# A change to a kernel

A Trainium2 kernel in raw Bass. Each change is traced through the code before it is run; then its result is given, and at the end why.

## The inputs

From the reference program:

~~~python
kernel_name = 'mk_flamingo_gated_d2_seqx_r2_84a324'
~~~

The reference program's inputs, by name, type and shape:

~~~text
x: float32 [8, 512, 512]
fside_BxSxS_0: float32 [8, 512, 512]
ctx_1024: float32 [8, 77, 512]
g_xattn: float32 [2]
g_ffn: float32 [2]
L0_xattn_Wq: float32 [512, 512]
L0_xattn_Wk: float32 [512, 512]
L0_xattn_Wv: float32 [512, 512]
L0_xattn_Wlq: float32 [512, 512]
L0_xattn_Wlk: float32 [512, 512]
L0_xattn_Wo: float32 [512, 512]
L0_xattn_bo: float32 [512]
L0_ffn_w1: float32 [2048, 512]
L0_ffn_conv_w: float32 [2048, 1, 3]
L0_ffn_conv_b: float32 [2048]
L0_ffn_w2: float32 [512, 2048]
L1_xattn_Wq: float32 [512, 512]
L1_xattn_bq: float32 [512]
L1_xattn_Wk: float32 [512, 512]
L1_xattn_bk: float32 [512]
L1_xattn_Wv: float32 [512, 512]
L1_xattn_bv: float32 [512]
L1_xattn_Wo: float32 [512, 512]
L1_xattn_bo: float32 [512]
L1_ffn_wf: float32 [512, 512]
L1_ffn_uf: float32 [512, 512]
L1_ffn_bf: float32 [512]
L1_ffn_wi: float32 [512, 512]
L1_ffn_ui: float32 [512, 512]
L1_ffn_bi: float32 [512]
L1_ffn_wc: float32 [512, 512]
L1_ffn_uc: float32 [512, 512]
L1_ffn_bc: float32 [512]
L1_ffn_wo: float32 [512, 512]
L1_ffn_uo: float32 [512, 512]
L1_ffn_bo: float32 [512]
L1_ffn_in_c: float32 [512]
~~~

## The kernel

This version passes the check below. Parts that the changes do not touch are left out, as marked.

~~~python
import concourse.bass as bass
from concourse import mybir
from contextlib import ExitStack
F32 = mybir.dt.float32
F32R = mybir.dt.float32r
BF16 = mybir.dt.bfloat16
FP16 = mybir.dt.float16
I8 = mybir.dt.int8
ALU = mybir.AluOpType
ACT = mybir.ActivationFunctionType
AX = mybir.AxisListType.X
P = 128
B = 8
S = 512
D = 512
T = S // P
C = D // P
H = 16
DH = D // H
HG = P // DH
G = 77
HID = 2048
HT = HID // P
# ... lines 24 to 27 left out
def f32(ap):
    return ap.bitcast(F32)
class Steps:
    def __init__(self, sem, turn, per, base=0):
        self.sem, self.turn, self.per, self.base, self.done = sem, turn, per, base, 0
# ... lines 33 to 39 left out
    def end(self):
        assert self.done == self.per, (self.done, self.per)
def start_at_one(eng, *sems):
    for sem in sems:
# ... lines 44 to 59 left out
    def sem(self, name):
        self.sems.append(self.nc.alloc_semaphore(f"{self.name}_{name}"))
        return self.sems[-1]
# ... lines 63 to 66 left out
def split3(nc, out, lhs, rhs, ks):
    terms = [(0, 0), (0, 1), (1, 0)]
    for i, k in enumerate(ks):
        for j, (a, b) in enumerate(terms):
            last = nc.tensor.matmul(out, lhs(a, k), rhs(b, k), start=(i == 0 and j == 0),
                                    stop=(i == len(ks) - 1 and j == len(terms) - 1))
    return last
# ... lines 74 to 96 left out
    def wait(self, eng, n=None):
        eng.wait_ge(self.lo_done, len(self.names) if n is None else n)
def context_pass(nc, ctx, Wlq, Wlk, Wk, Wv, bk, bv, w1, w2, wep_s, k1_s, v1_s, t1_s, t2_s, undo_s, next_wq, next_wk, x, f, WA, WB, XROW, FROW, ident, stored):
    N = B * G
    NT = -(-N // P)
    RING = 6
# ... lines 103 to 111 left out
    with Pass(nc, "ctx") as ps:
# ... lines 113 to 118 left out
        XT = [ps.sb(f"xt{h}", [P, C, N], F32R) for h in "hl"]
# ... lines 120 to 143 left out
        s_hi, s_lo, s_xt, s_xhi, s_xlo = (ps.sem(n) for n in ("hi", "lo", "xt", "xhi", "xlo"))
# ... lines 145 to 236 left out
        def _(pe):
# ... lines 238 to 265 left out
            for at, (kind, i) in enumerate(ORDER):
# ... lines 267 to 289 left out
                else:
                    c, half = i // 2, i % 2
# ... lines 292 to 302 left out
        def _(act):
            def high(name):
                act.wait_ge(s_w[name], 16)
                act.activation(W[name][0][:], stage[name], ACT.Copy).then_inc(s_hi, 1)
# ... lines 307 to 338 left out
            for kind, i in ORDER:
# ... lines 340 to 356 left out
                elif kind == "k":
                    c, half = i // 2, i % 2
# ... lines 359 to 486 left out
def attention_pass(nc, x, f, Wv, wep_s, o_s, W_QO, X, F, lead, ident, stored, s_store):
# ... lines 488 to 498 left out
    def own(kind, c, ahead=0):
# ... lines 500 to 554 left out
        kind, rel, turn = job
        return SEQUENCE.index((kind, here(turn) * C + rel))
    def former(job):
        at, turn = place(job), job[2]
# ... lines 559 to 563 left out
    with Pass(nc, "att") as ps:
# ... lines 565 to 567 left out
        XT = [ps.sb(f"xt{h}", [P, C, S], F32R) for h in "hl"]
        FT = [ps.sb(f"ft{h}", [P, C, S], F32R) for h in "hl"]
        QF = [ps.sb(f"raw{i}", [P, S]) for i in range(2)]
        WR = ps.sb("wr", [P, C, P])
        QT = [[ps.sb(f"q{h}{i}", [P, S], F32R) for i in range(C)] for h in "hl"]
        KT = [[ps.sb(f"k{h}{i}", [P, S], F32R) for i in range(C)] for h in "hl"]
# ... lines 574 to 582 left out
        pj_ps = [ps.ps(f"pj{i}", [P, 512]) for i in range(2)]
# ... lines 584 to 597 left out
        high = {n: ps.sem(f"high_{n}") for n in ("x", "f", "e", "k")}
# ... lines 599 to 725 left out
        def _(pe):
            def job(task, inner={}):
# ... lines 728 to 741 left out
                elif kind in ("q", "k"):
                    own = {"q": XT, "k": FT}[kind]
# ... lines 744 to 804 left out
            def for_maximum(turn, rel, m):
# ... lines 806 to 817 left out
                for r in range(2):
                    own = heads(2 * (m % 2) + r)
# ... lines 820 to 822 left out
            def first_rows(t):
# ... lines 824 to 831 left out
                own = slice(t * P, t * P + P)
# ... lines 833 to 862 left out
        def _(act):
            act.sem_inc(s_norm, T)
            def job(task):
# ... lines 866 to 881 left out
                elif kind in ("e", "k"):
                    wait_some(act, s_st, (n - 3) * T)
                    own = {"e": QT, "k": KT}[kind][0][c]
# ... lines 885 to 949 left out
        def _(dve):
            dve.sem_inc(s_dve, ROWS_N)
            dve.sem_inc(ln.s_var, 1)
            def job(task):
# ... lines 954 to 961 left out
                elif kind in ("e", "k"):
                    own = {"e": QT, "k": KT}[kind]
# ... lines 964 to 1034 left out
            def ahead():
# ... lines 1036 to 1048 left out
                dve.tensor_tensor(lead.BO[low, :], OT[low, :], f32(lead.BO[low, :]), ALU.subtract).then_inc(s_bolo, 1)
# ... lines 1050 to 1061 left out
            def following(i):
                if i == 1:
                    dve.wait_ge(s_nexthi, 1)
                    dve.tensor_tensor(W_QO[0][1][:], F[:], f32(W_QO[0][0][:]), ALU.subtract).then_inc(s_nextlo, 1)
                if i == 2:
                    dve.wait_ge(s_nexthi, 2)
                    dve.tensor_tensor(W_QO[1][1][:], f32(W_QO[1][1][:]), f32(W_QO[1][0][:]),
                                      ALU.subtract).then_inc(s_nextlo, 1)
# ... lines 1070 to 1077 left out
class Lead:
# ... lines 1079 to 1083 left out
        self.BO = tile("out_bias", [P, D], F32R)
# ... lines 1085 to 1091 left out
    def quantised_rows(self, dve, XN, me, first_factors_read=None, rows_read=None):
# ... lines 1093 to 1102 left out
        me.inc(dve.tensor_scalar(self.XQ[:], XN[:], ROUND, 127.0, ALU.subtract, ALU.min))
def row_broadcast(pe, out, columns, ident):
    for t in range(T):
        last = pe.matmul(out[:, t * P:t * P + P], columns[:, t:t + 1].broadcast_to([P, P]), ident,
                         start=True, stop=True)
    return last
def quantised_ffn_pass(nc, x, o_s, w1, w2, x2_s, next_wq, next_wo, WO, O, X, XN, lead, ident, heads_stored, s_store):
    GROUPS = HT // HG
    PAIRS = HT // 2
    with Pass(nc, "ffn") as ps:
        W1 = ps.sb("w1", [P, C, HID], BF16)
        W2 = ps.sb("w2", [P, HT, D], BF16)
        CW, CB, pick, BO, TG, TGX, undo = lead.CW, lead.CB, lead.pick, lead.BO, lead.TG, lead.TGX, lead.undo
# ... lines 1116 to 1124 left out
        QB = ps.sb("qb", [P, S])
        HS = [ps.sb(f"hs{i}", [P, HG, S + 2]) for i in range(2)]
        SS = ps.sb("ss", [P, HT, S])
        S8 = [ps.sb(f"s8{i}", [P, HG, S], I8) for i in range(2)]
        SQ = ps.sb("sq", [P, HT, S], BF16)
# ... lines 1130 to 1138 left out
        s_w1 = [ps.sem(f"w1load{i}") for i in range(GROUPS)]
# ... lines 1140 to 1142 left out
        s_xm, s_xr, s_xt, s_xqt, s_row1, s_row2, s_fb, s_qb = (
# ... lines 1144 to 1146 left out
        s_amT, s_scaled, s_quant, s_y, s_out = (ps.sem(n) for n in ("amT", "scaled", "quant", "y", "out"))
        ROWS_N = lead.ROWS_N
        RAW = W1[:].bitcast(F32).rearrange("p k n -> p (k n)")
        raw = [RAW[:, D * C * i:D * C * i + D * C].rearrange("p (k n) -> p k n", k=C) for i in range(2)]
        COLS_N = 5
        MAX_N = GROUPS + 1
# ... lines 1153 to 1158 stand in the diff
        def quarter(i):
            return slice(DH * i, DH * i + DH)
        def known(b, value):
            return isinstance(b, int) and b < value
        @block.sync
        def _(sp):
            sp.sem_inc(s_o, 16)
            sp.sem_inc(s_x, 16)
            def load_first(group):
                own = slice(HG * P * group, HG * P * group + HG * P)
                sp.dma_start(W1[:, :, own], w1.rearrange("p (k n) -> p k n", k=C)[:, :, own]).then_inc(s_w1[group], 16)
# ... lines 1170 to 1172 left out
            for group in range(1, GROUPS):
# ... lines 1174 to 1200 left out
            for i, next_w in enumerate((next_wq, next_wo)):
# ... lines 1202 to 1214 left out
        def _(pe):
            pe.sem_inc(s_x1, T)
            def attention_out(a, t):
                if t == 0:
                    pe.wait_ge(s_olo, a + 1)
                elif t == 1 and not known(a, 1):
                    if known(a, 2):
                        pe.wait_ge(s_fb, 1)
                    else:
                        pe.wait_ge(s_qb, a - 1)
# ... lines 1225 to 1228 left out
                for k in range(C):
                    own = slice(t * P, t * P + P)
                    pe.matmul(out, OH[:, k, own], WO[0][:, k, :], start=False, stop=False)
                    pe.matmul(out, OH[:, k, own], WO[1][:, k, :], start=False, stop=False)
                    last = pe.matmul(out, OL[:, k, own], WO[0][:, k, :], start=False, stop=(k == C - 1))
                last.then_inc(s_x1, 1)
            def transposed_rows(a, c, back):
                if c == 0:
                    pe.wait_ge(s_rows, a * ROWS_N + ROWS_N)
                if c >= 2:
                    pe.wait_ge(s_xqt, a * C + c - 1)
                elif back:
                    pe.wait_ge(s_out, (a - 2) * T + 2 + c)
                for t in range(T):
                    last = pe.transpose((b_ps, a_ps)[c % 2][:].bitcast(BF16)[:, t * P:t * P + P],
                                        XQ[:, t, c * P:c * P + P], identb[:])
                last.then_inc(s_xt, 1)
# ... lines 1246 to 1261 left out
            def convolution(b, group):
                if group or not known(b, 1):
                    pe.wait_ge(s_silu, (b * GROUPS + group) * HG)
# ... lines 1265 to 1279 left out
            def second_factors(b, front):
                pe.wait_ge(s_cols, b * COLS_N + COLS_N)
                if front:
                    pe.wait_ge(s_fb, b + 2)
# ... lines 1284 to 1289 stand in the diff
                elif t < 2:
                    if front:
                        pe.wait_ge(s_xadd, (b + 2) * T + t + 3)
                    elif t == 1:
                        pe.wait_ge(s_qb, b + 1)
                elif t == 2 or not front:
                    pe.wait_ge(s_out, b * T + t - 1)
                else:
                    pe.wait_ge(s_fb, b + 3)
# ... lines 1299 to 1305 stand in the diff
                if part[-1] == HT - 1:
                    last.then_inc(s_y, 1)
            for c in range(C):
                transposed_rows(0, c, False)
# ... lines 1310 to 1313 left out
            def turn(b, back, front):
# ... lines 1315 to 1334 left out
                if back:
                    second(b - 1, 0, front)
                hidden(b, 7)
                if back:
                    second(b - 1, 1, front)
                convolution(b, 3)
                if back:
                    second(b - 1, 2, front)
# ... lines 1343 to 1347 left out
                if back:
                    second(b - 1, 3, front, range(HT // 2))
                if front:
                    hidden(b + 1, 1)
                if back:
                    second(b - 1, 3, front, range(HT // 2, HT))
# ... lines 1354 to 1364 left out
        def _(act):
            act.sem_inc(s_ohi, 1)
            def high(a):
                act.wait_ge(s_o, a * 16 + 16)
                act.activation(OH[:], f32(OL[:]), ACT.Copy).then_inc(s_ohi, 1)
            def laid_out(a):
                if not known(a, 1):
                    act.wait_ge(s_h, a * PAIRS)
                for c in range(C):
                    act.wait_ge(s_xt, a * C + c + 1)
                    act.activation(XQT[:, c, :], (b_ps, a_ps)[c % 2][:].bitcast(BF16)[:, 0:S],
                                   ACT.Copy).then_inc(s_xqt, 1)
# ... lines 1377 to 1379 left out
                act.activation(FB[:], b_ps[:], ACT.Copy).then_inc(s_fb, 1)
            laid_out(0)
            high(1)
            def silu(b, group):
                act.wait_ge(s_conv, b * GROUPS + group + 1)
                if not known(b, 1):
                    act.wait_ge(s_scaled, (b - 1) * GROUPS + group + 1)
                for r in range(HG):
                    i = HG * group + r
                    act.activation(SS[:, i, :], c_ps[:, r, :], ACT.Silu, bias=CB[:, i:i + 1]).then_inc(s_silu, 1)
            def absolute(b, group):
                act.wait_ge(s_silu, (b * GROUPS + group) * HG + HG)
# ... lines 1392 to 1395 left out
                act.activation((AB if group else AM)[:], SS[:, HG * group:HG * group + HG, :], ACT.Abs).then_inc(s_abs, 1)
            def second_row(b):
                act.wait_ge(s_row2, b + 1)
                if not known(b, 1):
                    act.wait_ge(s_scaled, b * GROUPS)
                act.activation(QB[:], b_ps[:], ACT.Copy).then_inc(s_qb, 1)
            def whole(b, group):
                act.wait_ge(s_scaled, b * GROUPS + group + 1)
                if group == 0 and not known(b, 1):
                    act.wait_ge(s_y, b * T)
                act.activation(SQ[:, HG * group:HG * group + HG, :], S8[group % 2][:], ACT.Copy).then_inc(s_quant, 1)
            def handed_on(b, back):
                if back:
# ... lines 1409 to 1411 left out
                    act.activation(XR[:], XM[:], ACT.Copy).then_inc(s_xr, 1)
                    act.wait_ge(s_xr, b)
                act.wait_ge(s_rows, (b + 1) * ROWS_N)
                act.activation(XM[:], X[:], ACT.Copy).then_inc(s_xm, 1)
            def turn(b, back, front, after):
# ... lines 1417 to 1432 left out
                if after:
                    high(b + 2)
# ... lines 1435 to 1443 left out
                turn(i + FIRST, True, True, True)
            turn(LAST, True, True, False)
            turn(B - 1, True, False, False)
            second_row(B - 1)
# ... lines 1448 to 1454 stand in the diff
                act.wait_ge(s_nextw[i], 16)
                act.activation(weights[0][:], raw[i], ACT.Copy).then_inc(s_nexthi, 1)
        @block.vector
        def _(dve):
# ... lines 1459 to 1463 left out
            dve.tensor_reduce(diagonal[:], ident[:].rearrange("p (j q) -> p q j", j=HG), AX, ALU.add).then_inc(s_dg, 1)
            dve.wait_ge(s_dg, 1)
            dve.tensor_tensor(DG[:], diagonal[:].unsqueeze(1).broadcast_to([P, HT * 3, DH]),
                              CW[:].unsqueeze(2).broadcast_to([P, HT * 3, DH]), ALU.mult).then_inc(s_dg, 1)
            dve.tensor_scalar(undo[:, 1:2], undo[:, 1:2], TG[:, 0:1], None, ALU.mult).then_inc(s_undo2, 1)
            dve.wait_ge(s_undo2, 1)
            def row_tile(a, t, me):
# ... lines 1471 to 1473 left out
                dve.scalar_tensor_tensor(X[:, t, :], (a_ps, b_ps)[t % 2][:], TGX[:, 0:1], X[:, t, :],
                                         ALU.mult, ALU.add).then_inc(s_xadd, 1)
                dve.wait_ge(s_xadd, a * T + t + 1)
                ln.statistics(dve, t, me)
            def low_half(a):
                dve.wait_ge(s_ohi, a + 1)
                dve.tensor_tensor(OL[:], f32(OL[:]), f32(OH[:]), ALU.subtract).then_inc(s_olo, 1)
            def scaled(b, pair):
                group, half = pair // 2, pair % 2
                if pair == 0:
                    dve.wait_ge(s_fb, b + 1)
                dve.wait_ge(s_h, b * PAIRS + pair + 1)
                if group >= 2 or not known(b, 1):
                    dve.wait_ge(s_conv, b * GROUPS + group - 1)
                dve.tensor_tensor(HS[group % 2][:, 2 * half:2 * half + 2, 1:S + 1], h_ps[:],
                                  FB[:].unsqueeze(1).broadcast_to([P, 2, S]), ALU.mult).then_inc(s_hs, 1)
            def magnitude(b, group):
                dve.wait_ge(s_abs, b * GROUPS + group + 1)
# ... lines 1492 to 1494 left out
            def fold(b):
                dve.wait_ge(s_max, b * MAX_N + GROUPS - 1)
                dve.tensor_tensor(AM[:, 0:2, :], AM[:, 0:2, :], AM[:, 2:4, :], ALU.max).then_inc(s_max, 1)
                dve.wait_ge(s_max, b * MAX_N + GROUPS)
                dve.tensor_tensor(AM[:, 0, :], AM[:, 0, :], AM[:, 1, :], ALU.max).then_inc(s_max, 1)
                dve.wait_ge(s_max, b * MAX_N + GROUPS + 1)
                dve.sem_inc(s_am, 1)
            def token_maxima(b):
# ... lines 1503 to 1505 left out
                me.join(dve)
                if not known(b, 1):
                    dve.wait_ge(s_row2, b)
# ... lines 1509 to 1514 stand in the diff
                if group > 1 or not known(b, 1):
                    dve.wait_ge(s_quant, b * GROUPS + group - 1)
                dve.tensor_tensor(S8[group % 2][:], SS[:, HG * group:HG * group + HG, :],
                                  QB[:].unsqueeze(1).broadcast_to([P, HG, S]), ALU.mult).then_inc(s_scaled, 1)
            def out_rows(b, t):
                if t == 0:
                    dve.wait_ge(s_xr, b + 1)
                dve.wait_ge(s_y, b * T + t + 1)
                dve.scalar_tensor_tensor(XR[:, t, :], (a_ps, b_ps)[t % 2][:], F2[:, t:t + 1], XR[:, t, :],
                                         ALU.mult, ALU.add).then_inc(s_out, 1)
            def turn(b, back, front, after):
                rows = Steps(s_rows, b + 1, ROWS_N)
                if not back:
                    low_half(1)
                if back:
                    token_maxima(b - 1)
                scaled(b, 2)
                if back:
                    rounded(b - 1, 0)
                scaled(b, 3)
# ... lines 1535 to 1539 left out
                scaled(b, 4)
# ... lines 1541 to 1544 left out
                scaled(b, 5)
                magnitude(b, 1)
                if front:
                    row_tile(b + 1, 3, rows)
# ... lines 1549 to 1557 stand in the diff
                if front:
                    lead.quantised_rows(dve, XN, rows, (s_row1, b + 1), (s_xt, (b + 1) * C))
                    rows.end()
                if back:
# ... lines 1562 to 1568 left out
                if front:
                    scaled(b + 1, 0)
                if after:
                    low_half(b + 2)
                if front:
                    scaled(b + 1, 1)
                if back:
                    out_rows(b - 1, 3)
            scaled(0, 0)
            scaled(0, 1)
# ... lines 1579 to 1582 left out
                turn(i + FIRST, True, True, True)
            turn(LAST, True, True, False)
            turn(B - 1, True, False, False)
            token_maxima(B - 1)
# ... lines 1587 to 1593 stand in the diff
                out_rows(B - 1, i)
                dve.wait_ge(s_nexthi, i + 1)
                dve.tensor_tensor(weights[1][:], raw[i], f32(weights[0][:]), ALU.subtract).then_inc(s_nextlo, 1)
            for t in range(2, T):
                out_rows(B - 1, t)
def context_attention_pass(nc, x2_s, g, bq, bo, k1_s, v1_s, x3_s, next_w, WQ, WO, X, XN, NEXT, ident, rows_stored, s_store):
# ... lines 1600 to 1610 left out
    def jobs_of(turn, c):
        here = MIDDLE if not isinstance(turn, int) else turn
# ... lines 1613 to 1617 left out
    def place(turn, job):
        kind, i, b = job
        if isinstance(b, int):
# ... lines 1621 to 1629 left out
    with Pass(nc, "xat") as ps:
        W = {"q": WQ, "o": WO}
        BQ = ps.sb("bq", [P, C])
        BO = ps.sb("bo", [P, D])
        TG = ps.sb("tg", [P, 2])
        XR = ps.sb("xr", [P, T, D])
        XT = [ps.sb(f"xt{h}", [P, C, S], F32R) for h in "hl"]
        QT = ps.sb("qt", [P, C, S])
        AT = [ps.sb(f"at{h}", [P, C, S], F32R) for h in "hl"]
# ... lines 1639 to 1649 left out
        pj_ps = [ps.ps(f"pj{i}", [P, 512]) for i in range(2)]
# ... lines 1651 to 1655 left out
        s_k = [ps.sem(f"k{half}") for half in range(2)]
# ... lines 1657 to 1689 left out
        def _(sp):
            start_at_one(sp, s_store)
            sp.dma_start(BO[:], bo.partition_broadcast(P)).then_inc(s_cols, 16)
# ... lines 1693 to 1698 left out
            def load_keys(b, half):
                sp.dma_start(K[:, 2 * half:2 * half + 2, :],
                             k1_s[bass.ds(b, 1), :, 2 * half:2 * half + 2, :]
                             .rearrange("o p c n -> p (o c) n")).then_inc(s_k[half], 16)
# ... lines 1703 to 1910 left out
        def _(dve):
            dve.sem_inc(s_dve, ln.DVE_N)
            dve.sem_inc(ln.s_var, 1)
            def job(turn, task):
                kind, i, b = task
                src = bank(turn, task)
                if kind == "out":
                    dve.wait_ge(s_bo, b + 1)
                    dve.wait_ge(made["out"], b * C + i + 1)
                    dve.scalar_tensor_tensor(XR[:, i, :], src, TG[:, 1:2], XR[:, i, :],
                                             ALU.mult, ALU.add).then_inc(taken["out"], 1)
                elif kind != "q":
                    halves, high = {"x": (XT, s_xhi), "att": (AT, s_ahi)}[kind]
                    dve.wait_ge(high, b * C + i + 1)
                    dve.tensor_tensor(halves[1][:, i, :], src, f32(halves[0][:, i, :]),
                                      ALU.subtract).then_inc(taken[kind], 1)
            def minus_max(b, c):
# ... lines 1928 to 1932 left out
                dve.tensor_tensor(SM[c % 2][:], s_v4, MX[c % 2][:].unsqueeze(3).broadcast_to([P, HG, T, G]),
                                  ALU.add).then_inc(s_sub, 1)
            def sums(b, c):
# ... lines 1936 to 1938 left out
                dve.tensor_reduce(SU[c % 2][:], E[c % 2][:], AX, ALU.add).then_inc(s_sum, 1)
# ... lines 1940 to 1950 left out
            def next_low(n):
                dve.wait_ge(s_nexthi, n + 1)
                dve.tensor_tensor(NEXT[n][1][:], STAGE[:], f32(NEXT[n][0][:]), ALU.subtract).then_inc(s_nextlo, 1)
            def group(b, c):
# ... lines 1955 to 1965 left out
                at = (b - B + 2) * C + c if isinstance(b, int) else -1
                if 0 <= at < 6 and at % 2:
                    next_low(at // 2)
                if isinstance(b, int) and b == B - 1:
# ... lines 1970 to 1987 left out
def recurrence_pass(nc, x3_s, gates, wo, uo, bo, in_c, xt_s, WO, YC, XT, WX, X, XN, ident, rows_stored):
    with Pass(nc, "rec") as ps:
# ... lines 1990 to 1995 left out
        BO = ps.sb("bo", [P, D])
        XW = ps.sb("xw", [P, C, S])
        SW = ps.sb("sw", [P, C, D])
        C2 = ps.sb("c2", [P, C, S])
        CH = [ps.sb(f"c{h}", [P, C, S], F32R) for h in "hl"]
# ... lines 2001 to 2006 left out
        g_ps = [[ps.ps(f"g{n}{i}", [P, 512]) for n in range(3)] for i in range(2)]
        pj_ps = [ps.ps(f"pj{i}", [P, 512]) for i in range(2)]
        s_ones, s_cols, s_act0, s_dve0 = (ps.sem(n) for n in ("ones", "cols", "act0", "dve0"))
        ps.sems.append(rows_stored)
        ln = LayerNorm(ps, X, XN)
        s_wl = [ps.sem(f"wl{i}") for i in range(4)]
        s_whi, s_wlo = ps.sem("whi"), ps.sem("wlo")
# ... lines 2014 to 2020 stand in the diff
        whole_stages = [GA[:, 0:C, :], C2[:], XN[:], SW[:]]
        block = ps.block()
        def stage_of(i):
            return i % 2 if i < NG else i - NG + 2
        def load(eng, i):
            eng.dma_start(whole_stages[stage_of(i)], kxn(names[i][0])).then_inc(s_wl[stage_of(i)], 16)
        def high_half(act, i):
            if i == 0:
                act.wait_ge(rows_stored, (B - 1 + T) * 16 + 1)
            act.wait_ge(s_wl[stage_of(i)], 16 if i >= NG else 16 * (i // 2 + 1))
            act.activation(names[i][1][0][:], whole_stages[stage_of(i)], ACT.Copy, scale=names[i][2]).then_inc(s_whi, 1)
        def low_half(dve, i):
            dve.wait_ge(s_whi, i + 1)
            dve.scalar_tensor_tensor(names[i][1][1][:], whole_stages[stage_of(i)], names[i][2],
                                     f32(names[i][1][0][:]), ALU.mult, ALU.subtract).then_inc(s_wlo, 1)
        @block.sync
        def _(sp):
# ... lines 2038 to 2047 left out
            sp.dma_start(BO[:], bo.partition_broadcast(P)).then_inc(s_cols, 16)
            for i in range(2, NG):
                sp.wait_ge(s_wlo, i - 1)
                load(sp, i)
            def store(b):
                sp.wait_ge(s_xw, b * C + C)
                sp.dma_start(xt_s[bass.ds(b, 1), :, :].rearrange("o p n -> (o p) n"),
                             XW[:].rearrange("p c n -> p (c n)")).then_inc(s_store, 16)
# ... lines 2056 to 2060 left out
            load(sp, NG + 1)
            sp.wait_ge(s_pj, B * C)
            load(sp, NG)
# ... lines 2064 to 2072 left out
        def _(pe):
            def transposed_rows(a, c):
                pe.wait_ge(s_dve, (a + 1) * ln.DVE_N)
                if c == 0 and isinstance(a, int) and a == 1:
                    pe.wait_ge(s_b0, 1)
                if c >= 2 or not isinstance(a, int) or a:
                    pe.wait_ge(s_xw, a * C + c - 1)
                for t in range(T):
                    last = pe.transpose(pj_ps[c % 2][:, t * P:t * P + P], XN[:, t, c * P:c * P + P], ident[:])
                last.then_inc(s_pj, 1)
            for c in range(C):
                transposed_rows(0, c)
            def gate_part(m, n, part, alone):
                W, R = ((WX, XT), (WU, CH))[part]
                for k in range(C):
                    for i, (a, c) in enumerate(((0, 0), (0, 1), (1, 0))):
                        last = pe.matmul(g_ps[m % 2][n][:], W[n][a][:, k, m * P:m * P + P],
                                         R[c][:, k, :], start=(part == 0 and k == 0 and i == 0),
                                         stop=((part == 1 or alone) and k == C - 1 and i == 2))
                return last
            def first_state():
                pe.wait_ge(s_cc, 2)
                for n in range(3):
                    pe.wait_ge(s_wlo, 1 + n)
                    pe.wait_ge(s_lo, C)
                    if n == 2:
                        pe.wait_ge(s_u0row, 1)
                    for k in range(C):
                        for half in range(2):
                            last = pe.matmul(pj_ps[n % 2][0:2, :], CC[:, k, :], WU[n][half][:, k, :],
                                             start=(k == 0 and half == 0), stop=(k == C - 1 and half == 1))
                    last.then_inc(s_u0, 1)
                pe.wait_ge(s_ones, 1)
                pe.wait_ge(s_u0row, 3)
                for n in range(3):
                    for m in range(C):
                        last = pe.matmul(pj_ps[1][:, n * C + m:n * C + m + 1], U0[n][:, m * P:m * P + P],
# ... lines 2110 to 2130 stand in the diff
                        if m == C - 1 and more:
                            for c in ((0, 1), (2,), (3,))[n]:
                                transposed_rows(b + 1, c)
                        gate_part(m, n, 1, False).then_inc(s_g, 1)
            first_turn()
# ... lines 2136 to 2151 stand in the diff
            def rows_high(a):
                if not isinstance(a, int) or a:
                    act.wait_ge(s_store, 1 + a * 16)
                    act.wait_ge(s_lo, a * C)
                for c in range(C):
                    act.wait_ge(s_pj, a * C + c + 1)
                    act.activation(XW[:, c, :], pj_ps[c % 2][:], ACT.Copy).then_inc(s_xw, 1)
                    act.wait_ge(s_xw, a * C + c + 1)
                    act.activation(XT[0][:, c, :], XW[:, c, :], ACT.Copy).then_inc(s_hi, 1)
            rows_high(0)
            act.wait_ge(s_cols, 80)
            act.activation(CC[:, :, 0], C0[:], ACT.Copy, scale=2.0).then_inc(s_cc, 1)
            for n in range(2):
                act.mul(BG[n][:], BG[n][:], 0.5).then_inc(s_act0, 1)
            def gates_and_state(b, more):
# ... lines 2167 to 2172 stand in the diff
                            act.wait_ge(s_c2, b * C + C)
                        else:
                            act.wait_ge(s_c2, b * C + C + m)
# ... lines 2176 to 2181 stand in the diff
            for i in range(NG):
                high_half(act, i)
            for n in range(3):
                act.wait_ge(s_u0, n + 1)
                act.activation(U0[n], pj_ps[n % 2][0:2, :], ACT.Copy).then_inc(s_u0row, 1)
            act.wait_ge(s_b0, 1)
            gates_and_state(0, True)
            with act.Fori(0, B - 2) as i:
# ... lines 2190 to 2199 stand in the diff
            dve.sem_inc(ln.s_var, 1)
            def rows_low(a):
                for c in range(C):
                    dve.wait_ge(s_hi, a * C + c + 1)
                    dve.tensor_tensor(XT[1][:, c, :], XW[:, c, :], f32(XT[0][:, c, :]),
                                      ALU.subtract).then_inc(s_lo, 1)
            rows_low(0)
            dve.wait_ge(s_cc, 1)
            dve.scalar_tensor_tensor(CC[:, :, 1], C0[:], 2.0, f32(CC[:, :, 0]), ALU.mult, ALU.subtract).then_inc(s_cc, 1)
            for i in range(NG):
                low_half(dve, i)
            dve.wait_ge(s_wlo, NG)
            for c in range(C):
                dve.tensor_scalar(C2[:, c, :], C0[:, c:c + 1].broadcast_to([P, S]), 2.0, None,
                                  ALU.mult).then_inc(s_c2, 1)
            dve.wait_ge(s_act0, 2)
            dve.wait_ge(s_u0col, 1)
            for n in range(3):
                last = dve.scalar_tensor_tensor(B0[:, n, :], pj_ps[1][:, n * C:n * C + C], 0.5 if n < 2 else 1.0,
                                                BG[n][:], ALU.mult, ALU.add)
            last.then_inc(s_b0, 1)
            def turn(b, more):
                me = Steps(s_dve, b + 1, ln.DVE_N)
                for m in range(C):
                    if more and m == 1:
                        dve.wait_ge(s_x, (b + 2) * 16)
                        ln.moments(dve, me)
                    if more and m == 2:
                        dve.wait_ge(s_pj, b * C + C)
# ... lines 2229 to 2234 stand in the diff
                    dve.scalar_tensor_tensor(A2, GT[1], 1.0, GT[2], ALU.add, ALU.mult).then_inc(s_ig, 1)
# ... lines 2236 to 2253 stand in the diff
    ORDER = [B - 1] + list(range(B - 1))
    with Pass(nc, "out") as ps:
        TG = ps.sb("tg", [P, 2])
        X = [ps.sb(f"x{i}", [P, T, D]) for i in range(RING)]
        XW = [ps.sb(f"xw{i}", [P, C, S]) for i in range(RING)]
        XT = [[ps.sb(f"xt{h}{i}", [P, C, S], F32R) for h in "hl"] for i in range(2)]
# ... lines 2260 to 2262 left out
        s_xw = [ps.sem(f"xw{i}") for i in range(RING)]
        s_rows = [ps.sem(f"rows{i}") for i in range(RING)]
        s_store = [ps.sem(f"store{i}") for i in range(RING)]
        s_hi, s_lo, s_z, s_add, s_th, s_out = (ps.sem(n) for n in ("hi", "lo", "z", "add", "th", "out"))
        def rows(a, n):
            return a[ORDER[n]:ORDER[n] + 1, :, :].rearrange("o (t p) d -> p (o t) d", p=P)
        def halves(n):
            return XT[n % 2] if n else XT7
        block = ps.block()
        @block.sync
        def _(sp):
            def load_columns(n):
                if n > RING:
                    sp.wait_ge(s_lo, n - RING)
                sp.dma_start(XW[n % RING][:].rearrange("p c n -> p (c n)"),
                             xt_s[ORDER[n]:ORDER[n] + 1, :, :].rearrange("o p n -> (o p) n")
                             ).then_inc(s_xw[n % RING], 16)
# ... lines 2280 to 2290 left out
        def _(pe):
            for n in range(B):
                if n:
                    pe.wait_ge(s_lo, n)
                if n >= 2:
                    pe.wait_ge(s_add, n - 1)
                for t in range(T):
                    split3(nc, z_ps[n % 2][:, t, :], lambda h, k: halves(n)[h][:, k, t * P:t * P + P],
                           lambda h, k: WO[h][:, k, :], range(C)).then_inc(s_z, 1)
        @block.scalar
        def _(act):
            act.dma_start(TG[:], g.partition_broadcast(P)).then_inc(s_tg, 16)
            def high(n):
                r = n % RING
                act.wait_ge(s_xw[r], ((n - 1) // RING if r == 0 else n // RING) * 16 + 16)
                if n >= 3:
                    act.wait_ge(s_z, (n - 1) * T)
                if n >= 4:
                    act.wait_ge(s_lo, n - 2)
                act.activation(XT[n % 2][0][:], XW[r][:], ACT.Copy).then_inc(s_hi, 1)
# ... lines 2311 to 2336 left out
        def _(dve):
            def low(n):
                dve.wait_ge(s_hi, n)
                dve.tensor_tensor(XT[n % 2][1][:], XW[n % RING][:], f32(XT[n % 2][0][:]),
                                  ALU.subtract).then_inc(s_lo, 1)
            def finish(n, ts):
# ... lines 2343 to 2345 left out
                dve.scalar_tensor_tensor(X[r][:, ts, :], Z[n % 2][:, ts, :], TG[:, 1:2], X[r][:, ts, :],
                                         ALU.mult, ALU.add).then_inc(s_out, 1)
# ... lines 2348 to 2350 left out
            for n in range(B - 1):
# ... lines 2352 to 2354 left out
                dve.tensor_tensor(Z[n % 2][:], z_ps[n % 2][:], YC, ALU.add).then_inc(s_add, 1)
# ... lines 2356 to 2426 left out
~~~

## The check

Each version is built for the chip and then run in the instruction-level simulator with its race detector on. The run must end, and the outputs must be finite and agree with the reference within bounds. A version can fail by a data race, a semaphore race, a deadlock, NaN or inf, wrong values, a read of memory that it has not written, or a refusal by the build. The simulator fills memory that was never written with NaN and refuses most reads of bytes that still belong to an earlier tile.

## Change 1, to the kernel above

~~~diff
--- before.py
+++ after.py
@@ -1153,6 +1153,7 @@
         FIRST, LAST = 2, B - 2
         s_nextw = [ps.sem(f"nextw{i}") for i in range(2)]
         s_nexthi, s_nextlo, s_nextx, s_next = (ps.sem(n) for n in ("nexthi", "nextlo", "nextx", "next"))
+        s_half = ps.sem("half")
         block = ps.block()
         def batch_rows(a, b):
             return a[bass.ds(b, 1), :, :].rearrange("o (t p) d -> p (o t) d", p=P)
@@ -1284,6 +1285,8 @@
                 if not known(b, 1):
                     pe.wait_ge(s_out, b * T)
                 row_broadcast(pe, b_ps[:], Q2, ident[:]).then_inc(s_row2, 1)
+            def known_last(b):
+                return isinstance(b, int) and b == B - 1
             def second(b, t, front, part=range(HT)):
                 if part[0]:
                     pass
@@ -1299,7 +1302,9 @@
                 for i in part:
                     if t == 0 and i == 0 and known(b, 1):
                         pe.wait_ge(s_w2, 16)
-                    if t == 0 and i % HG == 0:
+                    if t == 0 and i == 0 and known_last(b):
+                        pe.wait_ge(s_half, 2)
+                    elif t == 0 and (i % HG == 0 or (i == 2 and known_last(b))):
                         pe.wait_ge(s_quant, b * GROUPS + i // HG + 1)
                     last = pe.matmul((a_ps, b_ps)[t % 2][:], SQ[:, i, t * P:t * P + P], W2[:, i, :],
                                      start=(i == 0), stop=(i == HT - 1))
@@ -1448,7 +1453,12 @@
             act.wait_ge(s_store, (B - 1) * T * 16)
             act.wait_ge(s_xm, B)
             act.activation(XR[:], XM[:], ACT.Copy).then_inc(s_xr, 1)
-            for group in range(GROUPS):
+            act.wait_ge(s_y, (B - 1) * T)
+            act.wait_ge(s_half, 1)
+            act.activation(SQ[:, 0:2, :], S8[0][:, 0:2, :], ACT.Copy).then_inc(s_half, 1)
+            act.wait_ge(s_scaled, (B - 1) * GROUPS + 1)
+            act.activation(SQ[:, 2:HG, :], S8[0][:, 2:HG, :], ACT.Copy).then_inc(s_quant, 1)
+            for group in range(1, GROUPS):
                 whole(B - 1, group)
             act.wait_ge(s_x1, B * T)
             for i, weights in enumerate((WO, O)):
@@ -1509,6 +1519,12 @@
                     dve.wait_ge(s_out, b * T)
                 quantising_columns(dve, me, A2, R2, Q2, F2, undo[:, 1:2])
                 me.end()
+            def rounded_half(half):
+                own = slice(2 * half, 2 * half + 2)
+                dve.wait_ge(s_qb, B)
+                dve.wait_ge(s_quant, (B - 1) * GROUPS)
+                dve.tensor_tensor(S8[0][:, own, :], SS[:, own, :], QB[:].unsqueeze(1).broadcast_to([P, 2, S]),
+                                  ALU.mult).then_inc(s_half if half == 0 else s_scaled, 1)
             def rounded(b, group):
                 if group == 0:
                     dve.wait_ge(s_qb, b + 1)
@@ -1549,9 +1565,9 @@
                     ln.aggregate(dve, rows)
                 if back:
                     rounded(b - 1, 3)
+                scaled(b, 6)
                 if front:
                     ln.scale(dve, b + 1, rows)
-                scaled(b, 6)
                 if front:
                     lead.row_maxima(dve, XN, rows)
                 scaled(b, 7)
@@ -1587,7 +1603,9 @@
             after = Steps(s_next, 0, ln.DVE_N)
             dve.wait_ge(s_nextx, 16)
             ln.moments(dve, after)
-            for group in range(GROUPS):
+            for half in range(2):
+                rounded_half(half)
+            for group in range(1, GROUPS):
                 rounded(B - 1, group)
             ln.scale(dve, B, after)
             for i, weights in enumerate((WO, O)):
@@ -2014,7 +2032,9 @@
         s_x, s_store, s_dve, s_pj, s_xw, s_hi, s_lo = (
             ps.sem(n) for n in ("x", "store", "dve", "pj", "xw", "hi", "lo"))
         s_g, s_gt, s_fc, s_ig, s_c2, s_chi, s_clo = (ps.sem(n) for n in ("g", "gt", "fc", "ig", "c2", "chi", "clo"))
-        s_yc, s_ycd = ps.sem("yc"), ps.sem("ycd")
+        s_yc, s_ycd, s_wx = ps.sem("yc"), ps.sem("ycd"), ps.sem("wx")
+        y_ps = pj_ps + g_ps[0][0:2]
+        LAST_C = WX[1]
         s_cc, s_u0, s_u0row, s_u0col, s_b0 = (ps.sem(n) for n in ("cc", "u0", "u0row", "u0col", "b0"))
         names = [(gates[n][1], WU[n], 0.5) for n in range(3)] + [(wo, WO, 1.0), (uo, WX[0], 0.5)]
         NW, NG = len(names), 3
@@ -2110,21 +2130,32 @@
                                          ones[:, 0:1], start=True, stop=True)
                 last.then_inc(s_u0col, 1)
             def first_turn():
-                pe.wait_ge(s_lo, C)
-                for m in range(C):
+                for k in range(C):
+                    pe.wait_ge(s_lo, k + 1)
+                    for n in range(3):
+                        for i, (a, c) in enumerate(((0, 0), (0, 1), (1, 0))):
+                            last = pe.matmul(g_ps[0][n][:], WX[n][a][:, k, 0:P], XT[c][:, k, :],
+                                             start=(k == 0 and i == 0), stop=(k == C - 1 and i == 2))
+                        if k == C - 1:
+                            last.then_inc(s_g, 1)
+                for m in range(1, C):
                     pe.wait_ge(s_gt, 1 + (3 * m - 3 if m >= 2 else 0))
                     for n in range(3):
+                        if m == C - 1:
+                            for c in ((), (0, 1), (2,))[n]:
+                                transposed_rows(1, c)
                         gate_part(m, n, 0, True).then_inc(s_g, 1)
                     if m == 1:
                         first_state()
-                for c in range(C):
-                    transposed_rows(1, c)
+                transposed_rows(1, C - 1)
             def turn(b, more):
                 pe.wait_ge(s_lo, b * C + C)
                 for m in range(C):
                     pe.wait_ge(s_gt, 1 + b * 12 + (3 * m - 3 if m >= 2 else 0))
                     for n in range(3):
-                        gate_part(m, n, 0, False)
+                        last = gate_part(m, n, 0, False)
+                        if m == C - 1 and not more:
+                            last.then_inc(s_wx, 1)
                     if m == 0:
                         pe.wait_ge(s_clo, b * C)
                     for n in range(3):
@@ -2136,16 +2167,20 @@
             with pe.Fori(0, B - 2) as i:
                 turn(i + 1, True)
             turn(B - 1, False)
-            pe.wait_ge(s_clo, B * C)
             pe.wait_ge(s_wlo, NW)
-            for t in range(T):
-                if t >= 2:
-                    pe.wait_ge(s_ycd, t - 1)
-                split3(nc, pj_ps[t % 2][:], lambda h, k: CH[h][:, k, t * P:t * P + P],
-                       lambda h, k: WX[0][h][:, k, :], range(C)).then_inc(s_yc, 1)
-        def state_high(act, turn, c):
+            pe.wait_ge(s_gt, 1 + (B - 1) * 12 + 9)
+            for k in range(C):
+                pe.wait_ge(s_clo, (B - 1) * C + k + 1)
+                for t in range(T):
+                    own = slice(t * P, t * P + P)
+                    for i, (a, c) in enumerate(((0, 0), (0, 1), (1, 0))):
+                        last = pe.matmul(y_ps[t][:], LAST_C[a][:, k, own], WX[0][c][:, k, :],
+                                         start=(k == 0 and i == 0), stop=(k == C - 1 and i == 2))
+                    if k == C - 1:
+                        last.then_inc(s_yc, 1)
+        def state_high(act, turn, c, into=CH):
             act.wait_ge(s_c2, turn * C + c + 1)
-            act.activation(CH[0][:, c, :], C2[:, c, :], ACT.Copy).then_inc(s_chi, 1)
+            act.activation(into[0][:, c, :], C2[:, c, :], ACT.Copy).then_inc(s_chi, 1)
         @block.scalar
         def _(act):
             start_at_one(act, s_gt)
@@ -2167,6 +2202,12 @@
                 for m in range(C):
                     if m == C - 1 and more:
                         rows_high(b + 1)
+                    elif m == C - 1:
+                        act.wait_ge(s_wx, 1)
+                        high_half(act, NG + 1)
+                        act.wait_ge(s_wx, 2)
+                        for c in range(C - 1):
+                            state_high(act, b + 1, c, LAST_C)
                     for n in range(3):
                         act.wait_ge(s_g, b * 12 + 3 * m + n + 1)
                         if m == 0:
@@ -2176,6 +2217,9 @@
                         bias = B0[:, n, m:m + 1] if isinstance(b, int) and b == 0 else BG[n][:, m:m + 1]
                         act.activation(GT[n], g_ps[m % 2][n][:], ACT.Tanh, bias=bias,
                                        scale=0.5 if n < 2 else 1.0).then_inc(s_gt, 1)
+                if not more:
+                    state_high(act, b + 1, C - 1, LAST_C)
+                    return
                 for c in range(C):
                     act.wait_ge(s_g, b * 12 + 12)
                     state_high(act, b + 1, c)
@@ -2190,10 +2234,9 @@
                 gates_and_state(i + 1, True)
             high_half(act, NG)
             gates_and_state(B - 1, False)
-            high_half(act, NG + 1)
-        def state_low(dve, turn, c):
+        def state_low(dve, turn, c, into=CH):
             dve.wait_ge(s_chi, turn * C + c + 1 - C)
-            dve.tensor_tensor(CH[1][:, c, :], C2[:, c, :], f32(CH[0][:, c, :]), ALU.subtract).then_inc(s_clo, 1)
+            dve.tensor_tensor(into[1][:, c, :], C2[:, c, :], f32(into[0][:, c, :]), ALU.subtract).then_inc(s_clo, 1)
         @block.vector
         def _(dve):
             dve.sem_inc(s_dve, ln.DVE_N)
@@ -2229,6 +2272,10 @@
                         ln.scale(dve, b + 1, me)
                     if more and m == 3:
                         rows_low(b + 1)
+                    if not more and m == 3:
+                        low_half(dve, NG + 1)
+                        for c in range(C - 1):
+                            state_low(dve, b + 1, c, LAST_C)
                     dve.wait_ge(s_gt, 1 + b * 12 + 3 * m + 1)
                     dve.scalar_tensor_tensor(A1, GT[0], 1.0, C2[:, m, :], ALU.add, ALU.mult).then_inc(s_fc, 1)
                     dve.wait_ge(s_gt, 1 + b * 12 + 3 * m + 3)
@@ -2236,18 +2283,19 @@
                     dve.wait_ge(s_ig, b * C + m + 1)
                     dve.wait_ge(s_fc, b * C + m + 1)
                     dve.scalar_tensor_tensor(C2[:, m, :], A1, 0.5, A2, ALU.mult, ALU.add).then_inc(s_c2, 1)
+                if not more:
+                    state_low(dve, b + 1, C - 1, LAST_C)
+                    return
                 for c in range(C):
                     state_low(dve, b + 1, c)
-                if more:
-                    me.end()
+                me.end()
             with dve.Fori(0, B - 1) as b:
                 turn(b, True)
             low_half(dve, NG)
             turn(B - 1, False)
-            low_half(dve, NG + 1)
             for t in range(T):
                 dve.wait_ge(s_yc, t + 1)
-                dve.tensor_tensor(YC[:, t, :], pj_ps[t % 2][:], BO[:], ALU.add).then_inc(s_ycd, 1)
+                dve.tensor_tensor(YC[:, t, :], y_ps[t][:], BO[:], ALU.add).then_inc(s_ycd, 1)
             dve.wait_ge(s_ycd, T)
 def output_pass(nc, x3_s, xt_s, g, WO, YC, XT7, out):
     RING = 3
~~~

### Trace

1. Hunks in order.
 - FFN: new semaphore `s_half`; helper `known_last`; `second` gets new waits at i=0 and i=2 for the last batch.
 - FFN ACT tail: group 0 of batch B-1 is split into two SQ copies (columns 0:2 and 2:4).
 - FFN DVE: `rounded_half` writes S8[0] in halves; `scaled(b, 6)` moves ahead of `ln.scale`; the tail uses the halves.
 - Recurrence: new `s_wx`; `y_ps` is four banks (pj0, pj1, g00, g10); `LAST_C = WX[1]`.
 - `first_turn`: m=0 becomes k-outer; transposes of row block 1 move into the m=3 loop.
 - `turn`: `s_wx` increments on the last batch.
 - Final product: k-outer over four banks, reading LAST_C.
 - ACT/DVE: `state_high`/`state_low` take `into`; `high_half`/`low_half` of NG+1 move inside the last turn.

2. `s_half`. DVE raises it to 1 with S8[0][:, 0:2]. ACT waits 1, copies SQ[:, 0:2] and raises it to 2. PE waits 2 at i=0. Half 1 raises `s_scaled` to (B-1)*4+1, ACT waits for exactly that, and its copy raises `s_quant` to (B-1)*4+1. PE waits for this at i=2. HG=4, so i=4, 8, 12 keep their waits. SQ reuse is covered by `act.wait_ge(s_y, (B - 1) * T)`, and S8[0] reuse by `s_quant` at (B-1)*4. The second increment of `s_half` follows the first through ACT's wait, so its values are unambiguous. Closed.

3. `scaled(b, 6)` earlier. It needs hidden(b,6) from PE and `s_conv` at b*4+2. Could PE need `ln.scale` before hidden(b,6)? The printed consumer of these rows, `transposed_rows`, waits for the full `s_rows` count, which comes from `quantised_rows`; that already followed scaled(b,6) and scaled(b,7). The PE lines around hidden(b,6) are left out; the printed part shows no cycle.

4. `s_wx` and WX reuse in the last turn. PE increments after `gate_part(3, n, 0, False)` for n=0,1,2. The Trainium skill's tensor engine page says MATMULs start and complete in program order, so `s_wx`>=1 means every read of WX[0] is over, and >=2 the same for WX[1]. ACT writes WX[0][0] after 1 and LAST_C[0] after 2. DVE writes the low halves after `s_whi`=5 and after `s_chi`, which follow those ACT instructions. The part-1 matmuls read WU and CH. Closed.

5. Counts of the last state. `s_c2` starts with C=4, so after m=c of turn B-1 it is B*4+c+1, which is what `state_high(act, B, c, LAST_C)` awaits. `s_chi` before it is (B-1)*4, and `state_low` awaits (B-1)*4+c+1. `s_clo` matches the PE wait (B-1)*4+k+1. ACT does c=0..2 before the m=3 gates, when DVE has only m=2 to finish, and GT of m=2 is already issued. No cycle appears.

6. Banks of the final product. `s_gt` at 1+(B-1)*12+9 covers the m=2 reads of g_ps[0]; m=3 uses g_ps[1]. The pj banks were read by rows_high(B-1), covered by `s_lo` at B*4. Each `y_ps[t]` holds one group with its own start at k=0. DVE reads bank t after `s_yc` t+1, when PE has no further write there. Closed.

7. `first_turn`, m=0. `s_lo` k+1 covers XT[0] and XT[1] of column k, because `rows_low` follows `s_hi`. Three banks, three starts, and `s_g` rises 1, 2, 3 in order at k=3. Closed.

8. `first_turn`, m=3, by hand. The tuple `((), (0, 1), (2,))[n]` gives this PE order: part 0 for n=0; transposed_rows(1,0) and (1,1); part 0 for n=1; transposed_rows(1,2); part 0 for n=2; then transposed_rows(1,3). Is there a deadlock? transposed_rows(1,0) needs `s_dve` 2*DVE_N, made by DVE before its m=2 gates; `s_xw` 3 is met already. transposed_rows(1,2) needs `s_xw` 5, made by ACT in rows_high(1) after its m=2 gates, whose `s_g` 7..9 are already issued. No cycle appears in the printed lines.

9. What does rows_high(1) write? For c=0 it waits `s_store`, `s_lo` 4 and `s_pj` 5, copies to XW, then does `act.activation(XT[0][:, c, :], XW[:, c, :], ACT.Copy)`. The destination is XT[0][:, 0, :], with no turn index: the same bytes that hold row block 0. `gate_part(m, n, 0, True)` has `W, R = ((WX, XT), (WU, CH))[part]`, so part 0 reads XT, with R[c][:, k, :] for k=0..3.

10. Does anything keep that write behind the reads? `s_pj` 5 comes from the transposes of transposed_rows(1,0), issued before part 0 for n=1 and n=2. Thus it proves only that n=0 and earlier reads are done. `s_lo` 4 is the old block's low half, long complete. `s_store` concerns the XW store. ACT runs `rows_high(b + 1)` before its m=3 waits on `s_g` 10..12, so those do not help. ACT then writes XT[0][:, 0, :] while PE still has 24 matmuls to run on XT.

11. Could PE be accidentally ahead? The part 0 for n=2 is issued only after transposed_rows(1,2), which waits `s_xw` 5, the increment of ACT's XW copy of c=0. ACT's next write to XT[0][:, 0, :] follows that same event, and n=2 reads XT[0][:, 0, :] first. The two are unordered and close in time. Column 1 behaves likewise: `s_pj` 6 is also available before n=1, so XT[0][:, 1, :] is overwritten without waiting for n=1 or n=2. DVE's rows_low(1) does the same to XT[1] after `s_hi` alone.

12. Comparison with `turn`: there the transposes stand in the second n loop, after all part-0 matmuls of m=3, and the loop between them reads CH. The old `first_turn` put them after every gate part. There `s_pj` did imply that XT had been read; here it no longer does.

13. Weighing. The FFN split, the WX[1] reuse and the final product close on printed waits. The transposes in `first_turn` leave ACT's and DVE's writes of XT unordered with PE's reads of XT for m=3, n=1 and n=2. No wait on any schedule covers them, so a race detector is expected to report it; wrong gate values would be a later consequence. The forecast is a data race on XT in the first turn of the recurrence.

Verdict before the run: it fails with a data race (chance of passing: 4 in 100).

### Result

The version failed with a data race.

~~~text
RaceCondition: Single-core race (core 0)
WRITE(weights_a_h) without proper synchronization with prior op READ(weights_a_h) which is PE instruction #10805, but this WRITE is only synchronized with PE instructions through #10798.
Prior Instruction I-12538 :  PE Matmult out=[dt.float32@rec_g11_set:[[512, 128], [1, 512]]] in=[dt.float32r@weights_a_h_set:[[2048, 128], [1, 512]], dt.float32r@row_weights1_l_set+384:[[2048, 128], [1, 128]]] start_tensor_calc=False stop_tensor_calc=False tile_size=(128, 128) tile_position=(0, 0) 
Current Instruction I-13342 : ACT Activation wait:S[rec_xw]>=5 out=[dt.float32r@weights_a_h_set:[[2048, 128], [1, 512]]] in=[dt.float32@rec_xw_set:[[2048, 128], [1, 512]], 0, 1, 0] func=ActivationFunctionType.Copy  update:S[rec_hi]++1
~~~

## Trying a fix

Steps 9 to 11 found it: `rec_xw` >= 5 is `rows_high(1)` at c=0, writing XT[0] (`weights_a_h`) while PE #10805 reads it into `rec_g11`, m=3, n=1; #10798 fits the `s_pj` 5 transpose. A repair must hold that write until `s_g` 12, keeping the early transposes.

~~~diff
--- before.py
+++ after.py
@@ -2192,4 +2192,6 @@
                     act.wait_ge(s_pj, a * C + c + 1)
                     act.activation(XW[:, c, :], pj_ps[c % 2][:], ACT.Copy).then_inc(s_xw, 1)
+                    if c == 0 and isinstance(a, int) and a == 1:
+                        act.wait_ge(s_g, 3 * C)
                     act.wait_ge(s_xw, a * C + c + 1)
                     act.activation(XT[0][:, c, :], XW[:, c, :], ACT.Copy).then_inc(s_hi, 1)
~~~

`s_g` 12 follows the last XT read of the first turn, and DVE's XT[1] writes follow through `s_hi`. The risk is a deadlock: `transposed_rows(1, 2)` needs `s_xw` 5 before the n=2 product, but ACT issues that XW copy ahead of the new wait. `transposed_rows(1, 3)` comes after `s_g` 12. Later turns already finish part 0 before transposing. A fault in the last turn could still have been hidden, though its printed waits close. Chance of passing: 88 in 100.

The patched version passed the check.

The run bears out the cause and reports no second fault. The "must" of the try was too strict: the write of a column needs only that column's last read in n=2, and `s_g` 12 is the first PE increment after that read. The patch cures it: every new XT write follows `s_g` 12, and the early transposes stay. It adds some order beyond that: the XW copies of columns 1 and 2 now also wait for `s_g` 12, losing their overlap with part 0 of n=2. The other hunks were not tested alone, and the patched version was not run on a chip.

## Why change 1 failed

Of the PE's own reads, a semaphore that the PE raises releases a buffer only for those the in-order PE queue places before that increment. Before the change every gate part of `first_turn` stood ahead of its transposes of block 1, so one wait on them covered XT too. The Trainium skill's architecture page calls unsynchronised concurrent access to one memory a real hazard, so a chip can feed new rows into the first turn's gates; not run.

The trace in hindsight. The forecast of a data race on XT was right. Steps 9 and 10 decided it and hold: XT has no turn index, and the transposes prove only the reads issued before them. Step 1 is inexact in one place: `transposed_rows(1, C - 1)` stays after the m=3 loop, as step 8 has it. Step 3 rested partly on left-out PE lines around hidden(b,6). The patched version keeps every other hunk, so the simulator accepts what steps 2 to 7 traced, though no run tested those hunks alone. The n=2 and XT[1] races of step 11 are absent there too.

To carry over. When work whose completion semaphore also released a buffer is moved earlier on an engine's in-order queue, list the reads of that buffer that now come after it, and check that the overwrite is ordered after the last of them, by its own engine's wait or through another engine's.
